# A change to a kernel

A Trainium2 kernel in raw Bass. Each change is traced through the code before it is run; then its result is given, and at the end why.

## The reference

~~~python
import numpy as np
import jax
import jax.numpy as jnp
def _softmax(x, axis=-1):
    return jax.nn.softmax(x, axis=axis)
def _gelu(x):
    return jax.nn.gelu(x, approximate=True)
def _silu(x):
    return jax.nn.silu(x)
def _sigmoid(x):
    return jax.nn.sigmoid(x)
def _layernorm(x, axis=-1, eps=1e-05):
    m = jnp.mean(x, axis=axis, keepdims=True)
    v = jnp.var(x, axis=axis, keepdims=True)
    return (x - m) / jnp.sqrt(v + eps)
def _scatter_add(tgt, idx, src, axis=0):
    return tgt.at[idx].add(src)
def _segment_sum(src, seg, n):
    return jax.ops.segment_sum(src, seg, n)
kernel_name = 'mk_seq_postln_d1_jaxref_r8_7190a7'
def setup_inputs(seed: int=0):
    np.random.seed(seed)
    _w = jnp.asarray
    def _L0_attn_setup():
        import jax, jax.numpy as jnp
        import numpy as np
        B, T, C, H = (2, 256, 128, 16)
        R = 32
        LORA_SCALE = 0.5
        HD = C // H
        def lora_linear(x, w, b, la, lb):
            return x @ w.T + b + LORA_SCALE * (x @ la.T @ lb.T)
        key = jax.random.key(seed)
        ks = jax.random.split(key, 8)
        std = 0.02
        return {'x': jax.random.normal(ks[0], (B, T, C), jnp.float32), 'w_attn': jax.random.normal(ks[1], (3 * C, C), jnp.float32) * std, 'b_attn': jnp.zeros((3 * C,), jnp.float32), 'la_attn': jax.random.normal(ks[2], (R, C), jnp.float32) * std, 'lb_attn': jax.random.normal(ks[3], (3 * C, R), jnp.float32) * std, 'w_proj': jax.random.normal(ks[4], (C, C), jnp.float32) * std, 'b_proj': jnp.zeros((C,), jnp.float32), 'la_proj': jax.random.normal(ks[5], (R, C), jnp.float32) * std, 'lb_proj': jax.random.normal(ks[6], (C, R), jnp.float32) * std}
    _L0_attn_in = _L0_attn_setup()
    def _L0_ffn_setup():
        import jax, jax.numpy as jnp
        import numpy as np
        NUM_EXPERTS = 8
        TOP_K = 2
        B, T, D, F = (4, 256, 128, 352)
        key = jax.random.key(seed)
        ks = jax.random.split(key, 5)
        return {'x': jax.random.normal(ks[0], (B, T, D), dtype=jnp.float32), 'router_w': jax.random.normal(ks[1], (D, NUM_EXPERTS), dtype=jnp.float32) * 0.02, 'gate_proj': jax.random.normal(ks[2], (NUM_EXPERTS, D, F), dtype=jnp.float32) * 0.02, 'up_proj': jax.random.normal(ks[3], (NUM_EXPERTS, D, F), dtype=jnp.float32) * 0.02, 'down_proj': jax.random.normal(ks[4], (NUM_EXPERTS, F, D), dtype=jnp.float32) * 0.02}
    _L0_ffn_in = _L0_ffn_setup()
    _d = {'L0_attn_x': _L0_attn_in['x'], 'L0_attn_w_attn': _L0_attn_in['w_attn'], 'L0_attn_b_attn': _L0_attn_in['b_attn'], 'L0_attn_la_attn': _L0_attn_in['la_attn'], 'L0_attn_lb_attn': _L0_attn_in['lb_attn'], 'L0_attn_w_proj': _L0_attn_in['w_proj'], 'L0_attn_b_proj': _L0_attn_in['b_proj'], 'L0_attn_la_proj': _L0_attn_in['la_proj'], 'L0_attn_lb_proj': _L0_attn_in['lb_proj'], 'L0_ffn_router_w': _L0_ffn_in['router_w'], 'L0_ffn_gate_proj': _L0_ffn_in['gate_proj'], 'L0_ffn_up_proj': _L0_ffn_in['up_proj'], 'L0_ffn_down_proj': _L0_ffn_in['down_proj']}
    _x0 = _d['L0_attn_x']
    _d['L0_attn_x'] = jax.random.normal(jax.random.fold_in(jax.random.key(seed), 1), (4, 512, 128), dtype=_x0.dtype)
    del _x0
    return _d
def reference(L0_attn_x, L0_attn_w_attn, L0_attn_b_attn, L0_attn_la_attn, L0_attn_lb_attn, L0_attn_w_proj, L0_attn_b_proj, L0_attn_la_proj, L0_attn_lb_proj, L0_ffn_router_w, L0_ffn_gate_proj, L0_ffn_up_proj, L0_ffn_down_proj):
    def _L0_attn_ref(x, w_attn, b_attn, la_attn, lb_attn, w_proj, b_proj, la_proj, lb_proj):
        import jax, jax.numpy as jnp
        import numpy as np
        B, T, C, H = (2, 256, 128, 16)
        R = 32
        LORA_SCALE = 0.5
        HD = C // H
        def lora_linear(x, w, b, la, lb):
            return x @ w.T + b + LORA_SCALE * (x @ la.T @ lb.T)
        Bsz, Tlen, Cdim = x.shape
        qkv = lora_linear(x, w_attn, b_attn, la_attn, lb_attn)
        q, k, v = jnp.split(qkv, 3, axis=2)
        rs = lambda t: t.reshape(Bsz, Tlen, H, HD).transpose(0, 2, 1, 3)
        q, k, v = (rs(q), rs(k), rs(v))
        att = jnp.einsum('bhqd,bhkd->bhqk', q, k) * (1.0 / np.sqrt(HD))
        causal = jnp.tril(jnp.ones((Tlen, Tlen), dtype=bool))
        att = jnp.where(causal[None, None], att, -jnp.inf)
        att = jax.nn.softmax(att, axis=-1)
        y = jnp.einsum('bhqk,bhkd->bhqd', att, v)
        y = y.transpose(0, 2, 1, 3).reshape(Bsz, Tlen, Cdim)
        return lora_linear(y, w_proj, b_proj, la_proj, lb_proj)
    def _L0_ffn_ref(x, router_w, gate_proj, up_proj, down_proj):
        import jax, jax.numpy as jnp
        import numpy as np
        NUM_EXPERTS = 8
        TOP_K = 2
        B, T, D, F = (4, 256, 128, 352)
        scores = jnp.einsum('btd,de->bte', x, router_w).astype(jnp.float32)
        probs = jax.nn.softmax(scores, axis=-1)
        routing_weights, routing_idx = jax.lax.top_k(probs, TOP_K)
        routing_weights = (routing_weights / jnp.sum(routing_weights, axis=-1, keepdims=True)).astype(x.dtype)
        one_hot = jax.nn.one_hot(routing_idx, NUM_EXPERTS, dtype=x.dtype)
        expert_w = jnp.einsum('btke,btk->bte', one_hot, routing_weights)
        dispatched = jnp.einsum('btd,btke->bted', x, one_hot)
        gate = jnp.einsum('bted,edf->btef', dispatched, gate_proj)
        up = jnp.einsum('bted,edf->btef', dispatched, up_proj)
        acts = jax.nn.silu(gate) * up
        expert_out = jnp.einsum('btef,efd->bted', acts, down_proj)
        return jnp.einsum('bted,bte->btd', expert_out, expert_w)
    x = L0_attn_x
    x = _layernorm(x + _L0_attn_ref(x, L0_attn_w_attn, L0_attn_b_attn, L0_attn_la_attn, L0_attn_lb_attn, L0_attn_w_proj, L0_attn_b_proj, L0_attn_la_proj, L0_attn_lb_proj), axis=-1)
    x = _layernorm(x + _L0_ffn_ref(x, L0_ffn_router_w, L0_ffn_gate_proj, L0_ffn_up_proj, L0_ffn_down_proj), axis=-1)
    return x
_drawn_inputs = setup_inputs
def setup_inputs(seed=0):
    import zlib
    import numpy as np
    out = dict(_drawn_inputs(seed))
    spreads = {'L0_attn_b_attn': (0.0, 0.398), 'L0_attn_b_proj': (0.0, 0.1)}
    factors = {'L0_attn_w_attn': 8.0,
     'L0_attn_la_attn': 8.0,
     'L0_attn_lb_attn': 8.0,
     'L0_attn_la_proj': 8.0,
     'L0_attn_lb_proj': 8.0,
     'L0_ffn_router_w': 8.0,
     'L0_ffn_gate_proj': 8.0,
     'L0_ffn_up_proj': 8.0,
     'L0_ffn_down_proj': 8.0}
    for name, (base, spread) in spreads.items():
        noise = np.random.default_rng([zlib.crc32(name.encode()), seed]).standard_normal(out[name].shape)
        drawn = base * np.exp(spread * noise) if base else spread * noise
        out[name] = jnp.asarray(drawn.astype(out[name].dtype))
    for name, factor in factors.items():
        out[name] = (out[name] * factor).astype(out[name].dtype)
    return out
~~~

## The kernel

This version passes the check below. Parts that the changes do not touch are left out, as marked.

~~~python
from contextlib import ExitStack
import concourse.bass as bass
from concourse import mybir
ALU = mybir.AluOpType
ACT = mybir.ActivationFunctionType
F32 = mybir.dt.float32
BF16 = mybir.dt.bfloat16
I32 = mybir.dt.int32
U32 = mybir.dt.uint32
AX_X = mybir.AxisListType.X
P = 128
def causal_attention_then_top2_experts(
# ... lines 13 to 17 left out
):
    B, T, C = x.shape
# ... lines 20 to 25 left out
    NEG = -3.0e38
    E = router_w.shape[1]
# ... lines 28 to 30 left out
    TB = T // P
    HQ = 4
    QPB = H // HQ
    G = B * QPB
    PARTS = 3
# ... lines 36 to 38 left out
    HALF = P // 2
# ... lines 40 to 44 left out
    ROW = C + 2
# ... lines 46 to 50 left out
    assert (T, C, D, TB, QPB) == (512, P, 8, 4, 4) and 3 * HALF // 8 == 24
# ... lines 52 to 54 left out
    with ExitStack() as ctx:
        def sb(name, shape, dt=F32):
            return ctx.enter_context(nc.sbuf_tensor(name, shape, dt))
        def pb(name, shape, dt=F32):
            return ctx.enter_context(nc.psum_tensor(name, shape, dt))
        def sem(name):
            return ctx.enter_context(nc.semaphore(name))
# ... lines 62 to 70 left out
        bqk = sb("bqk", [P, 2])
        bv_rows = sb("bv_rows", [P, C])
        bp_rows = sb("bp_rows", [P, C])
        identf = sb("identf", [P, P])
        identb = sb("identb", [P, P], BF16)
# ... lines 76 to 81 stand in the diff
        POFF = [HQ * sum(PW[:kb]) for kb in range(TB)]
        Pt = sb("Pt", [P, 2, HQ * sum(PW)])
        free_p = Pt[:, :, :].rearrange("p n t -> p (n t)")
        xT = free_p[:, 0:2 * T].rearrange("p (n t) -> p n t", n=2)
        qk = free_p[:, 2 * T:4 * T].rearrange("p (s t) -> p s t", s=2)
        rest = free_p[:, 4 * T:6 * T].rearrange("p (s t) -> p s t", s=2)
        early_parts = free_p[:, 6 * T:6 * T + 2 * PARTS * T].bitcast(BF16).rearrange("p (b s e t) -> p b s e t", b=2, s=2, e=PARTS)
        EARLY = 8 * T
        early = sb("early", [P, EARLY])
        late_parts = early[:, 0:2 * PARTS * T].bitcast(BF16).rearrange("p (b s e t) -> p b s e t", b=2, s=2, e=PARTS)
# ... lines 92 to 103 left out
        Qs = sb("Qs", [P, G, 2, T], BF16)
        Ks = sb("Ks", [P, G, HQ, T], BF16)
        V9 = sb("V9", [P, G, TB, HQ, D + 1])
        vst = sb("vst", [P, 2, TB, HQ, D + 1])
        negm = sb("negm", [P, 2, TB, HQ])
        mrest = sb("mrest", [P, 2, TB, HQ])
# ... lines 110 to 126 left out
        rows = reuse(2, TB, ROW)
        numbers = sb("numbers", [P, 2, NT], I32)
        lanes = sb("lanes", [P, TB, E])
        sc = sb("sc", [P, TB, E])
# ... lines 131 to 139 left out
        place = sb("place", [P, 2, TB], U32)
# ... lines 141 to 160 left out
        fill = sb("fill", [P, 2, ROW])
# ... lines 162 to 173 left out
        ys = take(OUT_RING * C).rearrange("p (n c) -> p n c", n=OUT_RING)
        back = Qs[:, :, :, :].rearrange("p g c t -> p (g c t)").bitcast(F32)[:, 0:2 * B * TB * C].rearrange("p (b j t c) -> p b j t c", b=B, j=2, t=TB)
        slot = [pb(f"slot{i}", [P, 2 * T]) for i in range(3)]
        pvo = pb("pvo", [P, T])
        misc = pb("misc", [P, T])
# ... lines 179 to 185 stand in the diff
        xT_full, xT_out = sem("xT_full"), sem("xT_out")
        q_full, k_full, v_full = sem("q_full"), sem("k_full"), sem("v_full")
        q_out, k_out, v_out = sem("q_out"), sem("k_out"), sem("v_out")
        qsplit, ksplit, split_chain = sem("qsplit"), sem("ksplit"), sem("split_chain")
        parts_stored = [[sem(f"parts_stored{s}{b}") for b in range(B)] for s in range(2)]
        stacks_loaded = [sem(f"stacks_loaded{b}") for b in range(B)]
        scores_for_max, max_done = sem("scores_for_max"), sem("max_done")
        scores_for_exp, exp_done = sem("scores_for_exp"), sem("exp_done")
        mchain, mparts_ready = sem("mchain"), sem("mparts_ready")
        mT_full, mT_copied = sem("mT_full"), sem("mT_copied")
        maxrows = [sem("maxrows0"), sem("maxrows1")]
        selected, vst_ready = sem("selected"), sem("vst_ready")
        pv_done, pvs_copied = sem("pv_done"), sem("pvs_copied")
        yT_full, rl_ready, y_done = sem("yT_full"), sem("rl_ready"), sem("y_done")
        pool_passed, dve_passed = sem("pool_passed"), sem("dve_passed")
        xb_ready, lists_ready = sem("xb_ready"), sem("lists_ready")
        fT_full, fT_out, proj_full = sem("fT_full"), sem("fT_out"), sem("proj_full")
# ... lines 203 to 209 stand in the diff
        xg_loaded = [sem(f"xg_loaded{i}") for i in range(RING)]
        xgT_full, xgT_ready = sem("xgT_full"), sem("xgT_ready")
        gate_full, gu_full, silu_done, h_ready = sem("gate_full"), sem("gu_full"), sem("silu_done"), sem("h_ready")
        hT_full, hT_ready, y_full, ys_ready = sem("hT_full"), sem("hT_ready"), sem("y_full"), sem("ys_ready")
        y_scattered = [sem(f"y_scattered{i}") for i in range(RING)]
        back_loaded = [sem(f"back_loaded{i}") for i in range(B)]
        first_added, shift_ready, norm2, last_half, out_stored = sem("first_added"), sem("shift_ready"), sem("norm2"), sem("last_half"), sem("out_stored")
# ... lines 217 to 222 stand in the diff
        def t_view(u, n):
            kb, _, heads = T_UNITS[u]
            return slot[n][:, :].rearrange("p (h k) -> p h k", k=[512, 512, 256, 128][kb])[:, 0:heads, 0:PW[kb]]
        def p_view(par, kb):
            return Pt[:, par, POFF[kb]:POFF[kb] + HQ * PW[kb]].rearrange("p (h q) -> p h q", h=HQ)
        def number_column(j):
            return rows[:, j, :, C:C + 1].rearrange("p t a -> p (t a)").bitcast(I32)
# ... lines 230 to 234 left out
        def expert_steps(eng, step):
            for s in range(LOOP_FROM):
                step(s, s % RING)
            with eng.Fori(0, (LOOP_ENDS - LOOP_FROM) // RING) as i:
                for r in range(RING):
                    step(RING * i + (LOOP_FROM + r), (LOOP_FROM + r) % RING)
            for s in range(LOOP_ENDS, ET + 2):
                step(s, s % RING)
        block = ctx.enter_context(nc.Block())
        @block.sync
        def _(sp):
# ... lines 246 to 271 left out
            def store_maxrows(g, par):
                sp.wait_ge(mT_copied, g + 1)
                for h in range(HQ):
                    sp.dma_start(Qs[HALF * (h % 2):HALF * (h % 2) + PARTS, bass.ds(g, 1), h // 2, :],
                                 mT[PARTS * h:PARTS * (h + 1), par, :]).then_inc(maxrows[par], 16)
# ... lines 277 to 279 left out
            sp.wait_ge(scores_for_exp, NU * G)
# ... lines 281 to 285 left out
            for e in range(0, E, 2):
                at = sp.value_load(fill_row[0:1, e:e + 1], min_val=e * REGION, max_val=e * REGION + TOKENS)
                sp.dma_start(rows_scratch[bass.ds(at, 2 * P), :].rearrange("(p a) c -> p (a c)", a=2),
                             fill[:, :, :].rearrange("p a c -> p (a c)")).then_inc(filled, 16)
            sp.wait_ge(tables_ready, 1)
            sp.wait_ge(scattered, 16 + 2 * TB * B * 16)
            sp.wait_ge(filled, 16 * E)
            def load_rows(j, ring, index=None):
                at = sp.value_load(row_of[0:1, bass.ds(j, 1)], min_val=0, max_val=E * REGION - P)
                sp.dma_start(xg[:, ring, :], rows_scratch[bass.ds(at, P), :]).then_inc(xg_loaded[ring], 16)
            sp.wait_ge(pv_done, G)
# ... lines 297 to 317 left out
        def _(pool):
            pool.dma_start(RW[:, :], router_w).then_inc(scattered, 16)
            pool.memset(identf[:, :], 0.0).then_inc(ident0, 1)
            pool.memset(maskb[:, :, :], 0.0).then_inc(ident0, 1)
            pool.wait_ge(ident0, 2)
            pool.affine_select(out=identf[:, :], in_=identf[:, :], compare_op=ALU.not_equal, fill=1.0,
                               base=0, pattern=[[-1, P]], channel_multiplier=1).then_inc(ident_ready, 1)
            pool.affine_select(out=maskb[:, :, :], in_=maskb[:, :, :], compare_op=ALU.is_ge, fill=NEG,
                               base=0, pattern=[[0, HQ], [-1, P]], channel_multiplier=1).then_inc(consts_ready, 1)
            pool.wait_ge(ident_ready, 1)
            pool.tensor_copy(identb[:, :], identf[:, :]).then_inc(consts_ready, 1)
            pool.memset(carry[:, :], 0.0)
            pool.memset(minus_half[:, :], -0.5)
            pool.memset(onesb[:, :], 1.0).then_inc(ident0, 1)
# ... lines 332 to 337 stand in the diff
                pool.memset(Qs[:, quads].rearrange("p g c t -> p (g c t)").bitcast(I32), 0).then_inc(zeroed, 1)
                pool.wait_ge(zeroed, 2 * i + 2)
                for a in range(2):
                    heads = Ks[HALF * a:HALF * a + PARTS, quads].rearrange("p g (c a) t -> p a (g c) t", a=2)[:, a]
                    last = pool.memset(heads.bitcast(I32), ONE_ONE)
                last.then_inc(blanked[b], 1)
                pool.wait_ge(blanked[b], 1)
            pool.iota(lanes[:, :, :], pattern=[[0, TB], [1, E]], base=0, channel_multiplier=0,
                      allow_small_or_imprecise_dtypes=True)
            pool.iota(numbers[:, :, :], pattern=[[TOKENS, 2], [P, NT]], base=0, channel_multiplier=1)
            pool.iota(steps16[:, :, :], pattern=[[0, E], [P, MAX_TILES]], base=0, channel_multiplier=0,
                      allow_small_or_imprecise_dtypes=True)
            pool.iota(tile_no[:, :, :], pattern=[[1, ET], [0, E]], base=0, channel_multiplier=0,
                      allow_small_or_imprecise_dtypes=True)
# ... lines 352 to 362 stand in the diff
            for t in range(NT):
                last = pool.tensor_tensor(X[:, t, :], X[:, t, :], bp_rows[:, :], ALU.add)
            last.then_inc(xb_ready, 1)
            def wait_counted(semaphore, count_):
                pool.wait_ge(semaphore, count_)
                pool.sem_inc(pool_passed, 1)
            def split_max(g, par):
                wait_counted(max_done, NU * g + NU)
                if not isinstance(g, int) or g >= 2:
                    wait_counted(mT_full, g - 1)
                m = negm[:, par]
                r = mrest[:, par]
                p = [mparts[:, par, :, :, e] for e in range(PARTS)]
# ... lines 376 to 382 left out
            def select(g, par, kb):
                wait_counted(exp_done, NU * g + [2, 4, 5, 6][kb])
                v = p_view(par, kb)[:, :, 0:P]
                pool.affine_select(out=v, in_=v, compare_op=ALU.is_ge, fill=0.0, base=0,
                                   pattern=[[0, HQ], [1, P]], channel_multiplier=-1).then_inc(selected, 1)
            def inverse_deviation(b):
                wait_counted(stats_ready, b + 1)
                pool.tensor_scalar(veps[:, :], mv[:, :, 1], EPS, None, ALU.add).then_inc(veps_ready, 1)
                pool.wait_ge(veps_ready, b + 1)
                pool.tensor_tensor(rstd[:, :], veps[:, :], minus_half[:, :], ALU.pow).then_inc(rstd_ready, 1)
            def number_rows(b):
                wait_counted(scattered, 16 + 2 * TB * 16 * b)
# ... lines 395 to 409 stand in the diff
                pool.tensor_copy(vst[:, par].rearrange("p t h d -> p (t h d)"),
                                 V9[:, bass.ds(g, 1)].rearrange("p g t h d -> p (g t h d)")).then_inc(vst_ready, 1)
# ... lines 412 to 444 stand in the diff
                                        ys[:, ring % OUT_RING, :], None, bounds_check=2 * TOKENS - 1,
                                        oob_is_err=False).then_inc(y_scattered[ring], 16)
            with pool.Fori(0, ET // RING) as i:
                for r in range(RING):
                    scatter_results(RING * i + r, r)
# ... lines 450 to 463 left out
        def _(act):
# ... lines 465 to 468 left out
            for b in range(B):
# ... lines 470 to 472 left out
                act.activation(xT[:, b % 2, :], misc[:, :], ACT.Copy).then_inc(xT_out, 1)
# ... lines 474 to 482 left out
            def copy_mT(g, par):
                act.wait_ge(mT_full, g + 1)
                act.activation(mT[:, par, :], miscb[0:HQ * PARTS, 0:T], ACT.Copy).then_inc(mT_copied, 1)
                if isinstance(g, int) and g < 2:
                    act.wait_ge(mT_copied, g + 1)
                    for h in range(HQ):
                        act.dma_start(Qs[HALF * (h % 2):HALF * (h % 2) + PARTS, g, h // 2, :],
                                      mT[PARTS * h:PARTS * (h + 1), par, :]).then_inc(maxrows[par], 16)
# ... lines 491 to 495 left out
            def copy_yT(b):
                act.wait_ge(fT_full, b + 1)
                act.activation(yT[:, :], misc[:, :], ACT.Copy).then_inc(fT_out, 1)
            def copy_x1(b):
                act.wait_ge(x1T_full, b + 1)
                act.activation(x1T[:, :], misc[:, :], ACT.Copy).then_inc(x1T_out, 1)
                act.activation(rows[:, 1, :, 0:C], rows[:, 0, :, 0:C], ACT.Copy).then_inc(rows_copied, 1)
                act.activation(X[:, bass.ds(b * TB, TB), :], rows[:, 0, :, 0:C], ACT.Copy).then_inc(rows_copied, 1)
            def exp_gap(b):
                act.wait_ge(gap_ready, b + 1)
                act.activation(egap[:, :], gap[:, :], ACT.Exp).then_inc(egap_ready, 1)
            def step(g, k, end=None, exps=True, pv=True, maxrows=True):
                par = k % 2
                for u in range(NU):
                    if exps:
                        kb, h0, heads = T_UNITS[u]
                        act.wait_ge(scores_for_exp, NU * g + u + 1)
                        if u == 0 and (not isinstance(g, int) or g >= 2):
                            act.wait_ge(pv_done, g - 1)
                        act.activation(p_view(par, kb)[:, h0:h0 + heads, :], t_view(u, (2 * u + 1) % 3), ACT.Exp,
                                       scale=SCALE).then_inc(exp_done, 1)
                    if u == 1 and maxrows:
                        copy_mT(g + 1, 1 - par)
                    if u == 2 and pv:
                        copy_pv(g - 1)
                    if u == 3 and end is not None and k == 3:
                        copy_x1(end)
                    if u == 4 and end is not None and k == 2:
                        copy_yT(end)
                    if u == 5 and end is not None and k == 3:
                        exp_gap(end)
# ... lines 527 to 544 left out
            for e in range(1, E, 2):
                at = act.value_load(fill_row[0:1, e:e + 1], min_val=e * REGION, max_val=e * REGION + TOKENS)
                act.dma_start(rows_scratch[bass.ds(at, 2 * P), :].rearrange("(p a) c -> p (a c)", a=2),
                              fill[:, :, :].rearrange("p a c -> p (a c)")).then_inc(filled, 16)
# ... lines 549 to 558 left out
            def expert_step(s, m, i=None):
                if not isinstance(s, int) or s < ET:
                    silu(s, m % 2)
                if not isinstance(s, int) or s >= 2:
                    j = s - 2
                    ring = (m - 2) % RING
                    if isinstance(s, int):
# ... lines 566 to 577 left out
        def _(dve):
            chain = [0]
            def link(instruction, carried=False):
                instruction.then_inc(dchain, 1)
                chain[0] += 1
                if loop[0] is None:
                    dve.wait_ge(dchain, chain[0])
                else:
                    dve.wait_ge(dchain, loop[0] * LINKS + chain[0])
# ... lines 587 to 593 stand in the diff
            for a in range(2):
                last = dve.memset(blank_k[HALF * a:HALF * a + PARTS, a, :], 1.0)
            last.then_inc(blanks_ready, 1)
            dve.wait_ge(blanks_ready, 2)
            def blank(b):
                for c in range(2):
                    dve.tensor_copy(Ks[:, QPB * b:QPB * (b + 1), 2 * c:2 * c + 2, :].rearrange("p g h t -> p g (h t)"),
                                    blank_k[:, :, :].rearrange("p (o a) t -> p o (a t)", o=1).broadcast_to([P, QPB, 2 * T]))
                dve.tensor_copy(Qs[:, QPB * b:QPB * (b + 1)].rearrange("p g c t -> p (g c) t"),
                                blank_q[:, :].rearrange("p (o t) -> p o t", o=1).broadcast_to([P, 2 * QPB, T])).then_inc(blanked[b], 1)
# ... lines 604 to 607 left out
            dve.tensor_scalar(lbT[:, :, :].rearrange("r j p -> r (j p)"), slot[1][0:LORA_R, 0:T], LORA_SCALE, None,
# ... lines 609 to 632 left out
            def row_max(g, par, u, n):
                qb, h0, heads = S_UNITS[u]
                dve.wait_ge(scores_for_max, NU * g + u + 1)
                if u == 0 and (not isinstance(g, int) or g >= 2):
                    dve.wait_ge(mparts_ready, g - 1)
                dve.tensor_reduce(negm[:, par, qb, h0:h0 + heads], s_view(u, n), AX_X, ALU.max,
                                  negate=True).then_inc(max_done, 1)
            def normalize(g, i):
                dve.wait_ge(yT_full, g + 1)
                v = misc[:, :].rearrange("p (t h e) -> p t h e", t=TB, h=HQ)
                dve.reciprocal(rl[:, :, :], v[:, :, :, D]).then_inc(rl_ready, 1)
                dve.wait_ge(rl_ready, g + 1)
                dve.tensor_tensor(Y[:, :, i * HQ * D:(i + 1) * HQ * D].rearrange("p t (h d) -> p t h d", h=HQ), v[:, :, :, 0:D],
                                  rl[:, :, :].rearrange("p t (h a) -> p t h a", a=1).broadcast_to([P, TB, HQ, D]),
                                  ALU.mult).then_inc(y_done, 1)
            def statistics(src, mean_variance):
                for t in range(TB):
                    last = dve.bn_stats(stats[:, t, :], src[:, t, :])
                link(last, carried=True)
# ... lines 652 to 654 left out
            def residual(b):
                dve.wait_ge(proj_full, b + 1)
                link(dve.tensor_tensor(XR[:, :, :].rearrange("p t c -> p (t c)"), misc[:, :],
                                       X[:, bass.ds(b * TB, TB), :].rearrange("p t c -> p (t c)"), ALU.add))
                statistics(XR, mv)
            def normed(b):
                dve.wait_ge(rstd_ready, b + 1)
                dve.wait_ge(scattered, 16 + 2 * TB * 16 * b)
                for t in range(TB):
                    last = dve.tensor_scalar(rows[:, 0, t, 0:C], XR[:, t, :], mv[:, t, 0:1], rstd[:, t:t + 1],
                                             ALU.subtract, ALU.mult)
# ... lines 666 to 672 stand in the diff
                for t in range(TB):
                    last = dve.max_index(topi[:, t, :], top[:, t, :], sc[:, t, :])
                dve.tensor_tensor(gap[:, :], top[:, :, 1], top[:, :, 0], ALU.subtract).then_inc(gap_ready, 1)
                link(last)
                link(dve.tensor_copy(topf[:, :, :].rearrange("p j t -> p t j"), topi[:, :, 0:2]))
# ... lines 678 to 680 left out
                link(last)
                link(dve.tensor_tensor(hots[:, :, :], hot[:, 0], hot[:, 1], ALU.add))
                with nc.allow_low_precision(reason="counts up to four are exact in bf16"):
                    dve.tensor_reduce(hot_sum[:, :], hots[:, :, :].rearrange("p t e -> p e t"), AX_X, ALU.add).then_inc(hot_ready, 1)
            def place_rows(b):
                dve.wait_ge(prefix_full, b + 1)
                for j in range(2):
                    last = dve.tensor_tensor(ranks[:, j], hot[:, j], misc[:, 0:TB * E].rearrange("p (t e) -> p t e", e=E), ALU.mult)
                link(last)
                if isinstance(b, int):
                    dve.tensor_copy(count[:, :], misc[:, TB * E:TB * E + E])
                link(dve.tensor_reduce(rank[:, :, :], ranks[:, :, :, :], AX_X, ALU.add))
                dve.tensor_tensor(carry[:, :], carry[:, :], hot_sum[:, :], ALU.add)
                dve.wait_ge(egap_ready, b + 1)
                link(dve.tensor_scalar(gap[:, :], egap[:, :], 1.0, None, ALU.add))
                link(dve.reciprocal(gap[:, :], gap[:, :]))
                dve.tensor_copy(rows[:, 0, :, C + 1], gap[:, :])
                dve.tensor_tensor(rows[:, 1, :, C + 1], gap[:, :], egap[:, :], ALU.mult)
                dve.scalar_tensor_tensor(out=place[:, :, :], in0=topf[:, :, :], scalar=float(REGION), in1=rank[:, :, :],
                                         op0=ALU.mult, op1=ALU.add).then_inc(place_ready, 1)
            def step(g, k, end=None, scores=True, pv=True):
                par = k % 2
                for u in range(NU):
                    if scores:
                        row_max(g + 2, par, u, (2 * u) % 3)
                    if end is not None and k == 3:
                        if u == 0:
                            residual(end)
                        if u == 1:
                            normed(end)
                        if u == 4:
                            choose(end)
                    if u == (4 if k == 3 else 3) and pv:
                        normalize(g - 1, (k + 1) % 4)
                    if end is not None and k == 3 and u == 5:
                        place_rows(end)
# ... lines 717 to 760 left out
            def copy_xT(j, two):
# ... lines 762 to 764 left out
                dve.tensor_copy(xgT[:, two, :], misc[:, 0:P]).then_inc(xgT_ready, 1)
# ... lines 766 to 772 left out
            def hidden(s, two):
                dve.wait_ge(silu_done, s + 1)
                dve.wait_ge(gu_full, s + 1)
                dve.tensor_tensor(hid[:, two, :], slot[two][:, T:T + F], sg[:, two, :], ALU.mult).then_inc(h_ready, 1)
# ... lines 777 to 807 left out
        def _(pe):
# ... lines 809 to 815 left out
            pe.wait_ge(ident_ready, 1)
# ... lines 817 to 825 left out
            pe.matmul(slot[2][:, 0:3 * C], LA[:, 0, :], lbT[:, 0:3, :].rearrange("r j p -> r (j p)"), start=False, stop=True,
                      skip_group_check=True).then_inc(weights_full, 1)
            for b in range(B):
# ... lines 829 to 831 left out
                for j, full, done in ((0, q_full, q_out), (1, k_full, k_out)):
                    if b >= 2:
                        pe.wait_ge(done, 2 * (b - 1))
                    pe.matmul(slot[2 * (b % 2)][:, j * T:(j + 1) * T], WT[:, j, :], xT[:, b % 2, :], start=True, stop=True).then_inc(full, 1)
# ... lines 836 to 839 left out
                for t in range(TB):
                    last = pe.matmul(slot[1][:, T + t * C:T + (t + 1) * C], xT[:, b % 2, t * P:(t + 1) * P], WT[:, 2, :], start=True, stop=True)
                last.then_inc(v_full, 1)
                if b == 0:
                    pe.wait_ge(late_loaded, 16 * LATE_DMAS)
                    pe.matmul(slot[1][:, 0:C], WP[:, :], identf[:, :], start=True, stop=False, skip_group_check=True)
                    pe.matmul(slot[1][:, 0:C], LA[:, 1, :], lbT[:, 3, :], start=False, stop=True, skip_group_check=True).then_inc(weights_full, 1)
            def scores_q(g, u, n):
                qb, h0, heads = S_UNITS[u]
                v = s_view(u, n)
                per_bank = {3: 1, 2: 1, 1: 2, 0: 4}[qb]
                for h in range(0, heads, per_bank):
                    pe.matmul(v[:, h:h + per_bank, qb * P:(qb + 1) * P], identb[:, :], maskb[:, 0:per_bank, :],
                              start=True, stop=False, skip_group_check=True)
                    for j in range(h, h + per_bank):
                        head = h0 + j
                        last = pe.matmul(v[:, j, :], Qs[:, bass.ds(g, 1), head // 2, qb * P:(qb + 1) * P],
# ... lines 857 to 869 stand in the diff
                for t in range(TB):
                    last = pe.transpose(miscb[0:HQ * PARTS, t * P:(t + 1) * P],
# ... lines 872 to 878 stand in the diff
                for h in range(HQ):
                    last = pe.matmul(pvo[32 * h:32 * h + D + 1, kb * P:T], vst[:, par, kb, h, :], p_view(par, kb)[:, h, :],
                                     start=(kb == 0), stop=(kb == TB - 1))
                if kb == TB - 1:
                    last.then_inc(pv_done, 1)
            def transpose_pv(g):
                pe.wait_ge(pvs_copied, g + 1)
                for t in range(TB):
                    last = pe.transpose(misc[:, t * P:(t + 1) * P], pvs[:, t * P:(t + 1) * P], identf[:, :])
                last.then_inc(yT_full, 1)
            def transpose_y(b):
                pe.wait_ge(y_done, QPB * b + QPB)
                for t in range(TB):
                    last = pe.transpose(misc[:, t * P:(t + 1) * P], Y[:, t, :], identf[:, :])
                last.then_inc(fT_full, 1)
            def project(b):
                pe.wait_ge(fT_out, b + 1)
                for t in range(TB):
                    last = pe.matmul(misc[:, t * C:(t + 1) * C], yT[:, t * P:(t + 1) * P], WPT[:, :], start=True, stop=True)
                last.then_inc(proj_full, 1)
            def transpose_x1(b):
                pe.wait_ge(x1_ready, b + 1)
                for t in range(TB):
                    last = pe.transpose(misc[:, t * P:(t + 1) * P], rows[:, 0, t, 0:C], identf[:, :])
                last.then_inc(x1T_full, 1)
            def route(b):
# ... lines 905 to 907 left out
                last.then_inc(router_full, 1)
            def count_before(b):
                pe.wait_ge(hot_ready, b + 1)
                pe.matmul(misc[:, 0:TB * E], before[:, :], hots[:, :, :].rearrange("p t e -> p (t e)"), start=True, stop=False, skip_group_check=True)
                for t in range(TB - 1):
                    n = TB - 1 - t
                    pe.matmul(misc[:, (t + 1) * E:TB * E].rearrange("p (t e) -> p t e", e=E), onesb[:, :],
                              hots[:, t:t + 1, :].broadcast_to([P, n, E]), start=False, stop=False, skip_group_check=True)
                pe.matmul(misc[:, 0:TB * E].rearrange("p (t e) -> p t e", e=E), onesb[:, :],
                          carry[:, :].rearrange("p (a e) -> p a e", a=1).broadcast_to([P, TB, E]), start=False, stop=False, skip_group_check=True)
                pe.matmul(misc[:, TB * E:TB * E + E], onesb[:, :], carry[:, :], start=False, stop=False, skip_group_check=True)
                pe.matmul(misc[:, TB * E:TB * E + E], onesb[:, :], hot_sum[:, :], start=False, stop=True,
                          skip_group_check=True).then_inc(prefix_full, 1)
            def step(g, k, end=None, scores=True, exps=True, maxrows_=True):
                static = isinstance(g, int)
                first = static and g == 0
                par = k % 2
                last4 = end is not None
                for u in range(NU):
                    if scores:
                        if first:
                            pe.wait_ge(max_done, NU * 2)
                        if not first or u >= 2:
                            pe.wait_ge(exp_done, NU * g + u - 1)
                        scores_q(g + 2, u, (2 * u) % 3)
                    if exps:
                        if u == 0:
                            pe.wait_ge(maxrows[par], 32 * (g - par) + 64)
                        if scores:
                            pe.wait_ge(max_done, NU * g + 2 * NU + u)
# ... lines 938 to 951 stand in the diff
                            pe.wait_ge(y_done, g - 1)
                            if k == 0 and not scores:
                                pe.wait_ge(place_ready, B - 1)
                            if k == 3 and last4:
                                pe.wait_ge(stats_ready, end + 1)
                        transpose_max(g + 1, 1 - par)
                    if u == 3 and last4 and k == 3:
                        pe.wait_ge(mT_copied, g + 2)
# ... lines 960 to 966 stand in the diff
                            pe.wait_ge(mT_copied, g + 2)
                        else:
                            pe.wait_ge(y_done, g - 1)
                        transpose_pv(g - 1)
                    if u == 4 and last4 and k == 2:
                        transpose_y(end)
                    if u == 5 and last4 and k == 2:
                        project(end)
                    if u == 5 and last4 and k == 3:
                        pe.wait_ge(y_done, g)
                        count_before(end)
            pe.wait_ge(consts_ready, 2)
# ... lines 979 to 981 left out
            for g in range(2):
                for u in range(NU):
                    n = NU * g + u
# ... lines 985 to 987 left out
                    if n == NU + 2:
                        pe.wait_ge(xT_out, B)
                        transpose_max(0, 0)
            step(0, 2)
            for b in range(1, B):
                pe.wait_ge(stacks_loaded[b], STACK_DMAS)
            step(1, 3)
            pe.wait_ge(lists_ready, 1)
# ... lines 996 to 1001 stand in the diff
                weighted_values(15, 1, kb)
            pe.wait_ge(y_done, 15)
            transpose_pv(15)
            transpose_y(B - 1)
            project(B - 1)
# ... lines 1007 to 1013 stand in the diff
                    pe.wait_ge(xg_loaded[ring], 16 * (j // RING + 1))
                else:
                    pe.wait_ge(xg_loaded[ring], 16 * ((j - ring) // RING + 1))
                if not isinstance(j, int) or j >= 1:
                    pe.wait_ge(xgT_ready, j)
                pe.transpose(misc[:, 0:P], xg[:, ring, 0:C], identf[:, :]).then_inc(xgT_full, 1)
            def gate_up(s, two, e):
                pe.wait_ge(xgT_ready, s + 1)
                if not isinstance(s, int) or s >= 2:
                    pe.wait_ge(h_ready, s - 1)
                for w, full in enumerate((gate_full, gu_full)):
                    pe.matmul(slot[two][:, w * T:w * T + F], xgT[:, two, :],
                              GUW[:, bass.ds(e, 1), w, :].rearrange("p e f -> p (e f)"), start=True, stop=True).then_inc(full, 1)
            def transpose_hidden(j, two):
                pe.wait_ge(h_ready, j + 1)
                for k, (f0, fn) in enumerate(FC):
                    last = pe.transpose(slot[2][0:fn, two * T + k * P:two * T + (k + 1) * P], hid[:, two, f0:f0 + fn], identf[:, :])
                last.then_inc(hT_full, 1)
            def down(j, two, e):
                pe.wait_ge(hT_ready, j + 1)
                if not isinstance(j, int) or j >= 1:
                    pe.wait_ge(ys_ready, j)
                for k, (f0, fn) in enumerate(FC):
                    last = pe.matmul(pvo[:, 0:C], hT[0:fn, two, k, :], DW[0:fn, bass.ds(e, 1), k, :].rearrange("p e c -> p (e c)"),
# ... lines 1038 to 1063 left out
            pe.wait_ge(exp_done, NU * G)
# ... lines 1065 to 1086 left out
    args.append(nc.dram_tensor("rows_scratch", (8 * (2048 + 256), 130), _mybir.dt.float32).ap())
# ... lines 1088 to 1091 left out
~~~

## The check

Each version is built for the chip and then run in the instruction-level simulator with its race detector on. The run must end, and the outputs must be finite and agree with the reference within bounds. A version can fail by a data race, a semaphore race, a deadlock, NaN or inf, wrong values, a read of memory that it has not written, or a refusal by the build. The simulator fills memory that was never written with NaN and refuses most reads of bytes that still belong to an earlier tile. The race detector takes semaphore waits and drains, with what follows from them, as order. Queue order serves between TensorE's matmuls and transposes, except in the row-tile case below; on another engine it does not order a compute instruction's write after an earlier compute instruction's read, whatever the distance. It also counts as data races, when nothing orders them, two engines on one PSUM bank and 32-partition quadrant, reads included; two matmuls from different row tiles of one tiling mode into one bank and quadrant; and two Pool instructions in which different Q7 cores both read or both write the same 16 partitions, the cores being counted from each operand's start partition. A wait on an engine's compute instruction covers its earlier compute instructions. Most reads of SBUF or PSUM bytes last written under another tensor's name are refused, padding included.

## Change 1, to the kernel above

~~~diff
--- before.py
+++ after.py
@@ -76,6 +76,7 @@
         before = sb("before", [P, P], BF16)
         onesb = sb("onesb", [P, P], BF16)
         maskb = sb("maskb", [P, HQ, P], BF16)
+        mask_after = sb("mask_after", [P, HQ, P], BF16)
         blank_k = sb("blank_k", [P, 2, T], BF16)
         blank_q = sb("blank_q", [P, T], BF16)
         PW = [(TB - kb) * P for kb in range(TB)]
@@ -179,7 +180,7 @@
         miscb = misc[:, :].bitcast(BF16)
         lb_loaded, w_loaded, late_loaded = sem("lb_loaded"), sem("w_loaded"), sem("late_loaded")
         x_loaded = [sem(f"x_loaded{b}") for b in range(B)]
-        consts_ready, ident_ready, ident0 = sem("consts_ready"), sem("ident_ready"), sem("ident0")
+        consts_ready, ident_ready, ident0, mask_ready = sem("consts_ready"), sem("ident_ready"), sem("ident0"), sem("mask_ready")
         blanks_ready, blanked = sem("blanks_ready"), [sem(f"blanked{b}") for b in range(B)]
         zeroed = sem("zeroed")
         weights_full, weights_out = sem("weights_full"), sem("weights_out")
@@ -203,7 +204,7 @@
         dchain = sem("dchain")
         stats_ready, veps_ready, rstd_ready = sem("stats_ready"), sem("veps_ready"), sem("rstd_ready")
         x1_ready, x1T_full, x1T_out, rows_copied = sem("x1_ready"), sem("x1T_full"), sem("x1T_out"), sem("rows_copied")
-        router_full, hot_ready, gap_ready, egap_ready = sem("router_full"), sem("hot_ready"), sem("gap_ready"), sem("egap_ready")
+        router_full, scores_copied, hot_ready, gap_ready, egap_ready = sem("router_full"), sem("scores_copied"), sem("hot_ready"), sem("gap_ready"), sem("egap_ready")
         prefix_full, place_ready, numbered, scattered = sem("prefix_full"), sem("place_ready"), sem("numbered"), sem("scattered")
         fills_ready, tables_ready, filled = sem("fills_ready"), sem("tables_ready"), sem("filled")
         experts_loaded = sem("experts_loaded")
@@ -217,6 +218,7 @@
         S_UNITS = [(3, 0, 2), (3, 2, 2), (2, 0, 2), (2, 2, 2), (1, 0, 4), (0, 0, 4)]
         T_UNITS = [(0, 0, 2), (0, 2, 2), (1, 0, 2), (1, 2, 2), (2, 0, 4), (3, 0, 4)]
         NU = len(S_UNITS)
+        MASKED_FROM = G - 2
         def s_view(u, n):
             qb, _, heads = S_UNITS[u]
             return slot[n][:, :].rearrange("p (h k) -> p h k", k=[128, 256, 512, 512][qb])[:, 0:heads, 0:(qb + 1) * P]
@@ -332,6 +334,10 @@
             pool.wait_ge(ident0, 3)
             pool.affine_select(out=before[:, :], in_=onesb[:, :], compare_op=ALU.is_gt, fill=0.0,
                                base=0, pattern=[[1, P]], channel_multiplier=-1)
+            pool.memset(mask_after[:, :, :], 0.0).then_inc(ident0, 1)
+            pool.wait_ge(ident0, 4)
+            pool.affine_select(out=mask_after[:, :, :], in_=mask_after[:, :, :], compare_op=ALU.is_ge, fill=NEG,
+                               base=0, pattern=[[0, HQ], [1, P]], channel_multiplier=-1).then_inc(mask_ready, 1)
             for i, b in enumerate(range(2, B)):
                 quads = slice(QPB * b, QPB * (b + 1))
                 pool.memset(Ks[:, quads].rearrange("p g h t -> p (g h t)").bitcast(I32), 0).then_inc(zeroed, 1)
@@ -352,11 +358,11 @@
             pool.iota(region_f[:, :], pattern=[[REGION, E]], base=0, channel_multiplier=0,
                       allow_small_or_imprecise_dtypes=True)
             pool.memset(lower[:, :, :], 1.0).then_inc(ident0, 1)
-            pool.wait_ge(ident0, 4)
+            pool.wait_ge(ident0, 5)
             pool.affine_select(out=lower[:, :, :], in_=lower[:, :, :], compare_op=ALU.is_ge, fill=0.0,
                                base=0, pattern=[[1, E], [-1, E]], channel_multiplier=0)
             pool.memset(fill[:, :, :], 0.0).then_inc(ident0, 1)
-            pool.wait_ge(ident0, 5)
+            pool.wait_ge(ident0, 6)
             pool.memset(fill[:, :, C:C + 1].bitcast(I32), NO_ROW).then_inc(lists_ready, 1)
             pool.wait_ge(xT_full, B)
             pool.wait_ge(late_loaded, 16 * LATE_DMAS)
@@ -395,15 +401,15 @@
                 for j in range(2):
                     last = pool.tensor_copy(number_column(j), numbers[:, j, bass.ds(b * TB, TB)])
                 last.then_inc(numbered, 1)
-            def scatter_rows(b, t):
-                if t == 0:
+            def scatter_rows(b, j, t):
+                if j == 0 and t == 0:
                     wait_counted(place_ready, b + 1)
                     wait_counted(rows_copied, 2 * b + 2)
                     wait_counted(numbered, b + 1)
-                for j in range(2):
-                    pool.indirect_dma_start(rows_scratch, bass.IndirectOffsetOnAxis(place[:, j, t:t + 1], 0),
-                                            rows[:, j, t, :], None).then_inc(scattered, 16)
+                pool.indirect_dma_start(rows_scratch, bass.IndirectOffsetOnAxis(place[:, j, t:t + 1], 0),
+                                        rows[:, j, t, :], None).then_inc(scattered, 16)
             def step(g, k, end=None, chosen_before=None, scores=True):
+                selects = not isinstance(g, int) or g < MASKED_FROM
                 par = k % 2
                 if not isinstance(g, int) or g >= 2:
                     wait_counted(pv_done, g - 1)
@@ -412,33 +418,35 @@
                 if end is not None:
                     inverse_deviation(end)
                 for kb in range(TB):
-                    select(g, par, kb)
+                    if selects:
+                        select(g, par, kb)
                     if kb == 1 and end is not None:
                         number_rows(end)
                     if kb == TB - 1 and scores:
                         split_max(g + 2, par)
                     if chosen_before is not None:
-                        scatter_rows(chosen_before, kb)
+                        scatter_rows(chosen_before, k, kb)
             split_max(0, 0)
             split_max(1, 1)
             pool.wait_ge(v_out, B)
             step(0, 2)
             step(1, 3)
             step(2, 0)
+            step(3, 1)
             with pool.Fori(0, B - 2) as b:
-                step(4 * b + 3, 1)
                 step(4 * b + 4, 2)
                 step(4 * b + 5, 3, end=b)
                 step(4 * b + 6, 0, chosen_before=b)
-            step(G - 5, 1)
+                step(4 * b + 7, 1, chosen_before=b)
             step(G - 4, 2)
             step(G - 3, 3, end=B - 2)
             step(G - 2, 0, chosen_before=B - 2, scores=False)
-            step(G - 1, 1, scores=False)
+            step(G - 1, 1, chosen_before=B - 2, scores=False)
             inverse_deviation(B - 1)
             number_rows(B - 1)
-            for t in range(TB):
-                scatter_rows(B - 1, t)
+            for j in range(2):
+                for t in range(TB):
+                    scatter_rows(B - 1, j, t)
             def scatter_results(j, ring):
                 wait_counted(ys_ready, j + 1)
                 pool.indirect_dma_start(chosen_scratch, bass.IndirectOffsetOnAxis(xg[:, ring, C:C + 1].bitcast(U32), 0),
@@ -587,7 +595,7 @@
                     if carried:
                         dve.sem_inc(dve_passed, 1)
             loop = [None]
-            LINKS = 12
+            LINKS = 11
             dve.memset(blank_k[:, :, :].rearrange("p a t -> p (a t)").bitcast(F32), 0.0)
             dve.memset(blank_q[:, :].bitcast(F32), 0.0).then_inc(blanks_ready, 1)
             dve.wait_ge(blanks_ready, 1)
@@ -666,7 +674,10 @@
                 last.then_inc(x1_ready, 1)
             def choose(b):
                 dve.wait_ge(router_full, b + 1)
-                link(dve.tensor_copy(sc[:, :, :].rearrange("p t e -> p (t e)"), misc[:, 0:TB * E]), carried=True)
+                dve.tensor_copy(sc[:, :, :].rearrange("p t e -> p (t e)"), misc[:, 0:TB * E]).then_inc(scores_copied, 1)
+                dve.wait_ge(scores_copied, b + 1)
+                if not isinstance(b, int):
+                    dve.sem_inc(dve_passed, 1)
                 for t in range(TB):
                     last = dve.max(top[:, t, :], sc[:, t, :])
                 link(last, carried=True)
@@ -857,13 +868,19 @@
                                          Ks[:, bass.ds(g, 1), head, 0:(qb + 1) * P],
                                          start=False, stop=True, skip_group_check=True)
                 last.then_inc(scores_for_max, 1)
-            def scores_k(g, u, n):
+            def scores_k(g, u, n, masked):
                 kb, h0, heads = T_UNITS[u]
                 v = t_view(u, n)
                 for j in range(heads):
                     head = h0 + j
                     last = pe.matmul(v[:, j, :], Ks[:, bass.ds(g, 1), head, kb * P:(kb + 1) * P],
-                                     Qs[:, bass.ds(g, 1), head // 2, kb * P:T], start=True, stop=True)
+                                     Qs[:, bass.ds(g, 1), head // 2, kb * P:T], start=True, stop=True,
+                                     skip_group_check=masked)
+                if masked:
+                    per_bank = {0: 1, 1: 1, 2: 2, 3: 4}[kb]
+                    for h in range(0, heads, per_bank):
+                        last = pe.matmul(v[:, h:h + per_bank, 0:P], identb[:, :], mask_after[:, 0:per_bank, :],
+                                         start=False, stop=True, skip_group_check=True)
                 last.then_inc(scores_for_exp, 1)
             def transpose_max(g, par):
                 pe.wait_ge(mparts_ready, g + 1)
@@ -872,7 +889,10 @@
                                         mparts[:, par, t].rearrange("p h e -> p (h e)"), identb[:, :])
                 last.then_inc(mT_full, 1)
             def weighted_values(g, par, kb):
-                pe.wait_ge(selected, TB * g + kb + 1)
+                if isinstance(g, int) and g >= MASKED_FROM:
+                    pe.wait_ge(exp_done, NU * g + [2, 4, 5, 6][kb])
+                else:
+                    pe.wait_ge(selected, TB * g + kb + 1)
                 if kb == 0:
                     pe.wait_ge(vst_ready, g + 1)
                     pe.wait_ge(pvs_copied, g)
@@ -938,14 +958,14 @@
                         else:
                             pe.wait_ge(max_done, NU * G)
                             pe.wait_ge(exp_done, NU * g + u - 2)
-                        scores_k(g, u, (2 * u + 1) % 3)
+                        scores_k(g, u, (2 * u + 1) % 3, masked=not scores)
                     if not first:
                         if u < 2:
                             weighted_values(g - 1, 1 - par, u)
                         if u == 2:
                             weighted_values(g - 1, 1 - par, 2)
                             weighted_values(g - 1, 1 - par, 3)
-                    if u == 1 and maxrows_:
+                    if u == (1 if scores else 0) and maxrows_:
                         if static and g <= 1:
                             pe.wait_ge(mT_copied, g + 1)
                         else:
@@ -960,7 +980,7 @@
                         transpose_x1(end)
                     if u == 4 and last4 and k == 3:
                         route(end)
-                        pe.wait_ge(gap_ready, end + 1)
+                        pe.wait_ge(scores_copied, end + 1)
                         transpose_pv(g - 1)
                     if u == 3 and not first and not (last4 and k == 3):
                         if maxrows_:
@@ -996,6 +1016,7 @@
             with pe.Fori(0, B - 1) as b:
                 for k in range(4):
                     step(4 * b + 2 + k, k, end=b)
+            pe.wait_ge(mask_ready, 1)
             step(14, 0, scores=False)
             step(15, 1, scores=False, maxrows_=False)
             for kb in range(TB):
@@ -1007,7 +1028,7 @@
             pe.wait_ge(stats_ready, B)
             transpose_x1(B - 1)
             route(B - 1)
-            pe.wait_ge(gap_ready, B)
+            pe.wait_ge(scores_copied, B)
             count_before(B - 1)
             def transpose_rows(j, ring):
                 if isinstance(j, int):
~~~

### Trace

**Step 1. The hunks in order.**
- SBUF gains `mask_after` [P, HQ, P] bf16, 1 KiB per partition.
- Semaphores gain `mask_ready` and `scores_copied`, and `MASKED_FROM = G - 2` = 14.
- Pool fills `mask_after` by memset and `affine_select`. The later `ident0` waits move from 4, 5 to 5, 6.
- `scatter_rows` takes `j`: four scatters in step k=0 and four in step k=1.
- Pool skips `select` for groups 14 and 15, and its loop is rotated.
- `LINKS` goes from 12 to 11. The copy into `sc` now increments `scores_copied`.
- `scores_k` gets `masked` and adds mask matmuls on `slot[n]`.
- `weighted_values` waits on `exp_done` for groups 14 and 15.
- `transpose_max` moves to u=0 when `scores` is false.
- PE waits on `scores_copied` where it waited on `gap_ready`, and on `mask_ready` before step 14.

**Step 2. Is the mask built in order, with the right triangle?** `ident0` reaches 2, then 3 (`onesb`), 4 (`mask_after`), 5 (`lower`) and 6 (`fill`). Each wait names exactly that count. The select keeps column - partition >= 0 and fills NEG elsewhere. Partitions are keys and columns are queries, the same condition as in `select`. With `identb` stationary, the product is the mask itself. -3.0e38 fits bf16. `pe.wait_ge(mask_ready, 1)` stands before step 14, the first reader.

**Step 3. Links on DVE.** Per batch before the change: residual 1, statistics 1, `sc` copy 1, max 1, max_index 1, `topf` 1, the partly hidden `link(last)` 1, `hots` 1, and four in `place_rows`, twelve in all. One is removed, so 11 matches. The max reads `sc` behind `dve.wait_ge(scores_copied, b + 1)`. `dve_passed` still rises once there in the loop. How the code after the loop seeds `chain` is left out.

**Step 4. Can PE overwrite `misc` too early without `gap_ready`?** In `choose` the printed read of `misc` is the copy into `sc`, which `scores_copied` covers. `transpose_pv` then writes `misc`. `count_before` waits on `hot_ready` and, through `y_done` g, on `normalize`. `gap` itself is ordered by `gap_ready` to ACT and `egap_ready` back to DVE. The ordering holds.

**Step 5. The Pool steps and scatters.** The sequence is 0, 1, 2, 3; then 4 to 7 for b=0 and 8 to 11 for b=1; then 12, 13, 14, 15. Parities are right. For b=0, j=0 goes out in step 6 and j=1 in step 7. `number_rows(1)` in step 9 waits for 16 + 128 = 144, all reachable by then. DVE `normed(1)` waits for the same 144 in its step with g=9, after Pool's step 7. ACT writes `rows[:, 1]` only after `x1T_full`, which follows `normed`. For b=2 the scatters sit in steps 14 and 15, and the last batch follows. The total is 16 + 2·4·4·16 = 528, as SP expects. No cycle is seen.

**Step 6. Is P reused safely without `select`?** ACT writes P for g=14 after `pv_done` >= 13, so group 12 has been consumed. PE reads kb after `exp_done` 6g + [2, 4, 5, 6], matching the unit list (two units for kb 0, two for kb 1, one each for kb 2 and 3). Step 14's `weighted_values(13, ...)` still uses `selected` up to 56 = 14·4, which Pool reaches. Hidden waiters on `selected` or `pool_passed`, if any, are not printed.

**Step 7. `transpose_max(15)` at u=0 of step 14.** It waits for `y_done` >= 13 and `place_ready` >= 3, so `normalize(12)` and `place_rows(2)` have read `misc`. Its input needs `mparts_ready` 16, from Pool step 13, which needs only the exps of group 13. `transpose_pv(13)` later waits for `mT_copied` 16. No race or cycle follows.

**Step 8. Do the mask matmuls really add?** In the masked path every head writes with `start=True`, and the mask follows with `start=False`. The Trainium skill's PSUM page says a first matmul clears the written bits of the whole 2 KiB bank in its quadrants, and a later non-first matmul overwrites wherever the bit is clear. So it matters how many heads share a bank.
- kb=0: stride 512 fp32, one head per bank. Bits for columns 0:512 are set, so the mask adds.
- kb=1: stride 512, width 384, one head per bank. It adds.
- kb=2: stride 256, width 256, four heads over two banks. Head 0 writes columns 0:256 of bank 0. Head 1's `start=True` clears the bank and sets only 256:512. Heads 2 and 3 repeat this in bank 1.
- kb=3: stride 128, four heads in one bank. After head 3 only columns 384:512 have bits.

**Step 9. Following kb=2.** The mask matmul for h=0 has `per_bank` 2 and covers `v[:, 0:2, 0:P]`, columns 0:128 and 256:384. Columns 256:384 have bits and become score + mask. Columns 0:128 have clear bits, so the diagonal scores of head 0 are replaced by the bare mask: 0 on allowed pairs, NEG on the others. Head 2 fares the same in the other bank. Columns 128:256 keep their data, since only bits were cleared.

For kb=3 the single mask matmul over all four heads replaces heads 0, 1 and 2 entirely and adds only to head 3. The older `scores_q` differs: there the `start=True` mask comes first over all heads of the bank, and the scores accumulate. The new order is reversed, and `skip_group_check` does not alter the bits.

**Step 10. What reaches the output?** ACT computes exp(SCALE·0) = 1 on the allowed pairs of those blocks, where exp(score - row maximum) was due; the maximum rides in the augmented rows of Qs, whose product was discarded. Forbidden pairs give 0. Everything stays finite and row sums stay positive. For groups 14 and 15, queries 256 to 511 get weight 1 for many keys, far above typical softmax weights with weights scaled by 8. Those heads feed batch 3's residual, layer norm and top-2 routing, so errors are large over half of that batch.

**Step 11. Remaining places.** Mask operands are bf16 in SBUF, and each output stays in one bank: 128, 128, 256 strided and 512 columns. The score and mask matmuls of `scores_k` all use K=128, so row tiles do not mix. The slot's next user follows `exp_done`. 1 KiB more SBUF cannot be totalled from the printed lines.

**Step 12. Weighing.** The races and waits examined close on printed lines. The certain fault is in `scores_k` with `masked` for kb=2 and kb=3: later heads' `start=True` clears earlier heads' bits, so the mask overwrites scores. It occurs on every schedule, raises no error and gives finite values. The forecast is wrong values in the last batch.

Verdict before the run: it gives wrong values (chance of passing: 4 in 100).

### Result

The version gave wrong values.

~~~text
output 0 (4, 512, 128): relative error 2.658e-01 (under 2e-2 is asked for); farthest at (3, 269, 1): -2.023066997528076 for 3.2837696075439453
~~~

## Trying a fix

Steps 8 and 9 found it; the message's farthest element (3, 269, 1) lies in batch 3 at query 269, inside the kb=2 key block, and 2.658e-01 is the resulting error. A repair must give each bank one `start=True` matmul, its first.

~~~diff
--- before.py
+++ after.py
@@ -871,12 +871,12 @@
             def scores_k(g, u, n, masked):
                 kb, h0, heads = T_UNITS[u]
+                per_bank = {0: 1, 1: 1, 2: 2, 3: 4}[kb]
                 v = t_view(u, n)
                 for j in range(heads):
                     head = h0 + j
                     last = pe.matmul(v[:, j, :], Ks[:, bass.ds(g, 1), head, kb * P:(kb + 1) * P],
-                                     Qs[:, bass.ds(g, 1), head // 2, kb * P:T], start=True, stop=True,
+                                     Qs[:, bass.ds(g, 1), head // 2, kb * P:T], start=not masked or j % per_bank == 0, stop=True,
                                      skip_group_check=masked)
                 if masked:
-                    per_bank = {0: 1, 1: 1, 2: 2, 3: 4}[kb]
                     for h in range(0, heads, per_bank):
                         last = pe.matmul(v[:, h:h + per_bank, 0:P], identb[:, :], mask_after[:, 0:per_bank, :],
~~~

In the masked path only heads 0 and 2 at kb=2, and head 0 at kb=3, clear their bank. Later heads find clear bits on disjoint columns and overwrite, setting them, so the mask adds to every head. Waits, counts and space stay as they were. The remaining risk is a second numerical fault hidden by the large error; the schedule itself already ran to the end, so that risk looks small. Chance of passing: 94 in 100.

The patched version passed the check.

The pass confirms that one `start=True` per bank keeps every masked head's score; the patched version was not run on a chip. The patch cures the fault and gives up nothing of the change: no wait is added and the mask still comes last. The cause's "A repair must give each bank one `start=True` matmul" is too strict: each head's mask matmul issued right after that head would also add, since a later clear leaves data intact. The sentence that only heads 0 and 2 at kb=2, and head 0 at kb=3, clear their bank holds for those two blocks alone: at kb=0 and kb=1 every head still clears its own bank.

## Why change 1 failed

The rule comes from the Trainium skill's PSUM page: a first matmul clears the `has_written` bits of its whole 2 KiB bank in its quadrants, not the data, and a later non-first matmul overwrites where the bit is clear.

Before the change nothing accumulated after the heads in `scores_k`, so a cleared bit cost nothing. A chip would be harmed too: the page describes these bits as measured on trn2, with wrong numbers and no error.

The trace in hindsight. The forecast was right. Steps 8 and 9 decided it: they follow the bits bank by bank for kb=2 and kb=3, and step 10 names the queries that suffer.

Step 7 has a false reason. It says that Pool step 13 "needs only the exps of group 13". That step also waits for `pv_done` 12 and, through `inverse_deviation(2)`, for `stats_ready` 3, and its `split_max(15, 1)` for `max_done` 96 and `mT_full` 14. The conclusion there still holds.

Steps 3, 6 and 11 rested partly on left-out lines: the hidden `link(last)`, other waiters, and the SBUF total. The patched version keeps those parts, so its pass settles them for the simulator.

To carry over. When a `start=False` matmul is to add to data that earlier matmuls wrote, list what shares each 2 KiB PSUM bank and quadrant, and check that no `start=True` matmul touches that bank and quadrant between the write of the data and the add.
